# Filler matmuls that keep the TensorEngine busy at seven idle points across both blocks, with the waits that free their PSUM banks

A Trainium2 kernel in raw Bass, reviewed for correctness before it was run.

## The reference

~~~python
import numpy as np
import jax
import jax.numpy as jnp
def _softmax(x, axis=-1):
    return jax.nn.softmax(x, axis=axis)
def _gelu(x):
    return jax.nn.gelu(x, approximate=True)
def _silu(x):
    return jax.nn.silu(x)
def _sigmoid(x):
    return jax.nn.sigmoid(x)
def _layernorm(x, axis=-1, eps=1e-05):
    m = jnp.mean(x, axis=axis, keepdims=True)
    v = jnp.var(x, axis=axis, keepdims=True)
    return (x - m) / jnp.sqrt(v + eps)
def _scatter_add(tgt, idx, src, axis=0):
    return tgt.at[idx].add(src)
def _segment_sum(src, seg, n):
    return jax.ops.segment_sum(src, seg, n)
kernel_name = 'mk_adj_ffn_d2_adj_r2_ffb9df'
def setup_inputs(seed: int=0):
    np.random.seed(seed)
    _w = jnp.asarray
    def _rec_inputs():
        import jax
        import jax.numpy as jnp
        _gk = jax.random.key(seed)
        x = -0.0005207 + 1.001 * jax.random.normal(jax.random.fold_in(_gk, 1), (2048, 128), jnp.float32)
        _w = (1.0 + jnp.arange(2048, dtype=jnp.float32)) ** (-0.5)
        _w = _w / _w.mean()
        _pij = jnp.clip(0.00390625 * _w[:, None] * _w[None, :], 0.0, 1.0)
        _a = jax.random.uniform(jax.random.fold_in(_gk, 2), (2048, 2048)) < _pij
        _a = jnp.logical_or(_a, jnp.eye(2048, dtype=bool))
        _af = _a.astype(jnp.float32)
        adj = _af
        return (x, adj)
    x, adj = _rec_inputs()
    def _L0_gnn_setup():
        import jax, jax.numpy as jnp
        import numpy as np
        N = 4096
        D_IN = 128
        D_OUT = 128
        key = jax.random.key(seed)
        k_x, k_a, k_w, k_bias = jax.random.split(key, 4)
        x = jax.random.normal(k_x, (N, D_IN), dtype=jnp.float32)
        A_shape = jax.random.randint(k_a, (N, N), 0, 2).astype(jnp.float32)
        A_shape = A_shape.at[jnp.arange(N), jnp.arange(N)].set(1.0)
        lim = 1.0 / np.sqrt(D_IN)
        W = jax.random.uniform(k_w, (D_OUT, D_IN), jnp.float32, -lim, lim)
        bias = jax.random.uniform(k_bias, (D_OUT,), jnp.float32, -lim, lim)
        b = jnp.ones((1,), dtype=jnp.float32)
        return {'x': x, 'A_shape': A_shape, 'W': W, 'bias': bias, 'b': b}
    _L0_gnn_all = _L0_gnn_setup()
    _L0_gnn_in = {k: v for k, v in _L0_gnn_all.items() if k in ('W', 'bias', 'b')}
    del _L0_gnn_all
    def _L0_ffn_setup():
        import jax, jax.numpy as jnp
        import numpy as np
        D_MODEL = 128
        N_EXPERTS = 16
        HIDDEN = 256
        SCALE = 0.02
        key = jax.random.key(seed)
        ks = jax.random.split(key, 5)
        x = jax.random.normal(ks[0], (4, 4096, D_MODEL), dtype=jnp.float32)
        gate_w = jax.random.normal(ks[1], (D_MODEL, N_EXPERTS), dtype=jnp.float32) * SCALE
        gate_b = jnp.zeros((N_EXPERTS,), dtype=jnp.float32)
        w1 = jax.random.normal(ks[2], (N_EXPERTS, D_MODEL, HIDDEN), dtype=jnp.float32) * SCALE
        w2 = jax.random.normal(ks[3], (N_EXPERTS, D_MODEL, HIDDEN), dtype=jnp.float32) * SCALE
        w3 = jax.random.normal(ks[4], (N_EXPERTS, HIDDEN, D_MODEL), dtype=jnp.float32) * SCALE
        return {'x': x, 'gate_w': gate_w, 'gate_b': gate_b, 'w1': w1, 'w2': w2, 'w3': w3}
    _L0_ffn_all = _L0_ffn_setup()
    _L0_ffn_in = {k: v for k, v in _L0_ffn_all.items() if k in ('gate_w', 'gate_b', 'w1', 'w2', 'w3')}
    del _L0_ffn_all
    def _L1_gnn_setup():
        import jax, jax.numpy as jnp
        import numpy as np
        D_IN = 128
        D_ATTN = 64
        STEPS = 2
        TOP_P = 0.9
        TAU = 1.0
        LN_EPS = 1e-05
        N_NODES = 4096
        def _top_p_attention(X, W1, W2, W3):
            q = X @ W1.T @ W2.T
            k = X @ W3.T
            logits = q @ k.T / TAU
            probs = jax.nn.softmax(logits, axis=-1)
            idx = jnp.argsort(-probs, axis=-1)
            sp = jnp.take_along_axis(probs, idx, axis=-1)
            cs = jnp.cumsum(sp, axis=-1)
            keep_sorted = cs - sp < TOP_P
            rows = jnp.arange(probs.shape[0])[:, None]
            mask = jnp.zeros(probs.shape, dtype=bool).at[rows, idx].set(keep_sorted)
            A = probs * mask
            return A / jnp.maximum(A.sum(-1, keepdims=True), 1e-12)
        key = jax.random.key(seed)
        ks = jax.random.split(key, 8)
        N, d, da, steps = (N_NODES, D_IN, D_ATTN, STEPS)
        X = jax.random.normal(ks[0], (N, d), dtype=jnp.float32)
        S = jax.random.uniform(ks[1], (N, N), dtype=jnp.float32)
        W1 = jax.random.normal(ks[2], (da, d), dtype=jnp.float32) / np.sqrt(d)
        W2 = jax.random.normal(ks[3], (da, da), dtype=jnp.float32) / np.sqrt(da)
        W3 = jax.random.normal(ks[4], (da, d), dtype=jnp.float32) / np.sqrt(d)
        U1 = jax.random.normal(ks[5], (steps, d, d), dtype=jnp.float32) / np.sqrt(d)
        U2 = jax.random.normal(ks[6], (steps, d, d), dtype=jnp.float32) / np.sqrt(d)
        ln_g = jnp.ones((d,), dtype=jnp.float32)
        ln_b = jnp.zeros((d,), dtype=jnp.float32)
        return {'X': X, 'S': S, 'W1': W1, 'W2': W2, 'W3': W3, 'U1': U1, 'U2': U2, 'ln_g': ln_g, 'ln_b': ln_b}
    _L1_gnn_all = _L1_gnn_setup()
    _L1_gnn_in = {k: v for k, v in _L1_gnn_all.items() if k in ('W1', 'W2', 'W3', 'U1', 'U2', 'ln_g', 'ln_b')}
    del _L1_gnn_all
    def _L1_ffn_setup():
        import math
        import jax, jax.numpy as jnp
        import numpy as np
        CAPACITY_FACTOR = 1.25
        TOP_K = 2
        LN_EPS = 1e-05
        def _layer_norm(x, gamma, beta):
            mu = jnp.mean(x, axis=-1, keepdims=True)
            var = jnp.var(x, axis=-1, keepdims=True)
            return (x - mu) * jax.lax.rsqrt(var + LN_EPS) * gamma + beta
        key = jax.random.key(seed)
        ks = jax.random.split(key, 4)
        B, S, D, F, E = (8, 2048, 128, 256, 8)
        x = jax.random.normal(ks[0], (B, S, D), dtype=jnp.float32)
        Wr = jax.random.normal(ks[1], (D, E), dtype=jnp.float32) / np.sqrt(D)
        br = jnp.zeros((E,), jnp.float32)
        W1 = jax.random.normal(ks[2], (E, D, F), dtype=jnp.float32) / np.sqrt(D)
        b1 = jnp.zeros((E, F), jnp.float32)
        W2 = jax.random.normal(ks[3], (E, F, D), dtype=jnp.float32) / np.sqrt(F)
        b2 = jnp.zeros((E, D), jnp.float32)
        gamma = jnp.ones((D,), jnp.float32)
        beta = jnp.zeros((D,), jnp.float32)
        return {'x': x, 'Wr': Wr, 'br': br, 'W1': W1, 'b1': b1, 'W2': W2, 'b2': b2, 'gamma': gamma, 'beta': beta}
    _L1_ffn_all = _L1_ffn_setup()
    _L1_ffn_in = {k: v for k, v in _L1_ffn_all.items() if k in ('Wr', 'br', 'W1', 'b1', 'W2', 'b2', 'gamma', 'beta')}
    del _L1_ffn_all
    return {'x': x, 'adj': adj, 'L0_gnn_W': _L0_gnn_in['W'], 'L0_gnn_bias': _L0_gnn_in['bias'], 'L0_gnn_b': _L0_gnn_in['b'], 'L0_ffn_gate_w': _L0_ffn_in['gate_w'], 'L0_ffn_gate_b': _L0_ffn_in['gate_b'], 'L0_ffn_w1': _L0_ffn_in['w1'], 'L0_ffn_w2': _L0_ffn_in['w2'], 'L0_ffn_w3': _L0_ffn_in['w3'], 'L1_gnn_W1': _L1_gnn_in['W1'], 'L1_gnn_W2': _L1_gnn_in['W2'], 'L1_gnn_W3': _L1_gnn_in['W3'], 'L1_gnn_U1': _L1_gnn_in['U1'], 'L1_gnn_U2': _L1_gnn_in['U2'], 'L1_gnn_ln_g': _L1_gnn_in['ln_g'], 'L1_gnn_ln_b': _L1_gnn_in['ln_b'], 'L1_ffn_Wr': _L1_ffn_in['Wr'], 'L1_ffn_br': _L1_ffn_in['br'], 'L1_ffn_W1': _L1_ffn_in['W1'], 'L1_ffn_b1': _L1_ffn_in['b1'], 'L1_ffn_W2': _L1_ffn_in['W2'], 'L1_ffn_b2': _L1_ffn_in['b2'], 'L1_ffn_gamma': _L1_ffn_in['gamma'], 'L1_ffn_beta': _L1_ffn_in['beta']}
def reference(x, adj, L0_gnn_W, L0_gnn_bias, L0_gnn_b, L0_ffn_gate_w, L0_ffn_gate_b, L0_ffn_w1, L0_ffn_w2, L0_ffn_w3, L1_gnn_W1, L1_gnn_W2, L1_gnn_W3, L1_gnn_U1, L1_gnn_U2, L1_gnn_ln_g, L1_gnn_ln_b, L1_ffn_Wr, L1_ffn_br, L1_ffn_W1, L1_ffn_b1, L1_ffn_W2, L1_ffn_b2, L1_ffn_gamma, L1_ffn_beta):
    import jax
    import jax.numpy as jnp
    def _L0_gnn_ref(x, A_shape, W, bias, b):
        import jax, jax.numpy as jnp
        import numpy as np
        N = 4096
        D_IN = 128
        D_OUT = 128
        y = jnp.linalg.norm(x, axis=-1, keepdims=True)
        A = x @ x.T / (y @ y.T)
        A = A * b
        A = jnp.tanh(A / 8.0) * 8.0
        A = jnp.exp(A) * A_shape
        A = A / jnp.sum(A, axis=-1, keepdims=True)
        x = A @ x
        return x @ W.T + bias
    def _L0_ffn_ref(x, gate_w, gate_b, w1, w2, w3):
        import jax, jax.numpy as jnp
        import numpy as np
        D_MODEL = 128
        N_EXPERTS = 16
        HIDDEN = 256
        SCALE = 0.02
        n_experts = w1.shape[0]
        logits = jnp.einsum('bsd,de->bse', x, gate_w) + gate_b
        probs = jax.nn.softmax(logits, axis=-1)
        top_probs, top_idx = jax.lax.top_k(probs, 2)
        top_probs = top_probs / jnp.sum(top_probs, axis=-1, keepdims=True)
        dispatch = jnp.sum(jax.nn.one_hot(top_idx, n_experts, dtype=x.dtype) * top_probs[..., None], axis=-2)
        h1 = jnp.einsum('bsd,edh->bseh', x, w1)
        h2 = jnp.einsum('bsd,edh->bseh', x, w2)
        hidden = jax.nn.silu(h1) * h2
        expert_out = jnp.einsum('bseh,eho->bseo', hidden, w3)
        return jnp.einsum('bseo,bse->bso', expert_out, dispatch)
    def _L1_gnn_ref(X, S, W1, W2, W3, U1, U2, ln_g, ln_b):
        import jax, jax.numpy as jnp
        import numpy as np
        D_IN = 128
        D_ATTN = 64
        STEPS = 2
        TOP_P = 0.9
        TAU = 1.0
        LN_EPS = 1e-05
        N_NODES = 4096
        def _top_p_attention(X, W1, W2, W3):
            q = X @ W1.T @ W2.T
            k = X @ W3.T
            logits = q @ k.T / TAU
            probs = jax.nn.softmax(logits, axis=-1)
            idx = jnp.argsort(-probs, axis=-1)
            sp = jnp.take_along_axis(probs, idx, axis=-1)
            cs = jnp.cumsum(sp, axis=-1)
            keep_sorted = cs - sp < TOP_P
            rows = jnp.arange(probs.shape[0])[:, None]
            mask = jnp.zeros(probs.shape, dtype=bool).at[rows, idx].set(keep_sorted)
            A = probs * mask
            return A / jnp.maximum(A.sum(-1, keepdims=True), 1e-12)
        N = X.shape[0]
        R = S + jnp.eye(N, dtype=X.dtype)
        R = R / R.sum(-1, keepdims=True)
        Z = jnp.zeros_like(X)
        Xf = X
        Xa = X
        for n in range(STEPS):
            A = _top_p_attention(Xa, W1, W2, W3)
            Xf = R @ Xf
            Xa = A @ Xa
            Z = Z + Xf @ U1[n].T + Xa @ U2[n].T
        h = X + Z
        mu = h.mean(-1, keepdims=True)
        var = jnp.mean((h - mu) ** 2, axis=-1, keepdims=True)
        return (h - mu) / jnp.sqrt(var + LN_EPS) * ln_g + ln_b
    def _L1_ffn_ref(x, Wr, br, W1, b1, W2, b2, gamma, beta):
        import math
        import jax, jax.numpy as jnp
        import numpy as np
        CAPACITY_FACTOR = 1.25
        TOP_K = 2
        LN_EPS = 1e-05
        def _layer_norm(x, gamma, beta):
            mu = jnp.mean(x, axis=-1, keepdims=True)
            var = jnp.var(x, axis=-1, keepdims=True)
            return (x - mu) * jax.lax.rsqrt(var + LN_EPS) * gamma + beta
        B, S, D = x.shape
        E = Wr.shape[1]
        N = B * S
        K = TOP_K
        logits = jnp.mean(x, axis=1) @ Wr + br
        routing_weights = jax.nn.softmax(logits, axis=-1)
        capacity = float(math.ceil(N * CAPACITY_FACTOR / E))
        expected_loads = routing_weights.sum(axis=0) * (N / B)
        scale = jnp.where(expected_loads > capacity, capacity / expected_loads, 1.0)
        routing_weights = jax.nn.softmax(routing_weights * scale, axis=-1)
        rw_tok = jnp.broadcast_to(routing_weights[:, None, :], (B, S, E)).reshape(N, E)
        top_w, top_i = jax.lax.top_k(rw_tok, K)
        top_w = jax.nn.softmax(top_w, axis=-1)
        xf = x.reshape(N, D)
        h = jax.nn.gelu(jnp.einsum('nd,edf->enf', xf, W1) + b1[:, None, :], approximate=False)
        y = jnp.einsum('enf,efd->end', h, W2) + b2[:, None, :]
        w_dense = jnp.zeros((N, E), x.dtype).at[jnp.arange(N)[:, None], top_i].add(top_w)
        out = jnp.einsum('ne,end->nd', w_dense, y).reshape(B, S, D)
        out = _layer_norm(out + x, gamma, beta)
        return out
    x = x + _L0_gnn_ref(_layernorm(x, axis=-1), adj, L0_gnn_W, L0_gnn_bias, L0_gnn_b)
    x = x + _L0_ffn_ref(_layernorm(x, axis=-1)[None], L0_ffn_gate_w, L0_ffn_gate_b, L0_ffn_w1, L0_ffn_w2, L0_ffn_w3)[0]
    x = x + _L1_gnn_ref(_layernorm(x, axis=-1), adj, L1_gnn_W1, L1_gnn_W2, L1_gnn_W3, L1_gnn_U1, L1_gnn_U2, L1_gnn_ln_g, L1_gnn_ln_b)
    x = x + _L1_ffn_ref(_layernorm(x, axis=-1)[None], L1_ffn_Wr, L1_ffn_br, L1_ffn_W1, L1_ffn_b1, L1_ffn_W2, L1_ffn_b2, L1_ffn_gamma, L1_ffn_beta)[0]
    return x
_drawn_inputs = setup_inputs
def setup_inputs(seed=0):
    import zlib
    import numpy as np
    out = dict(_drawn_inputs(seed))
    spreads = {'L0_ffn_gate_b': (0.0, 2.0),
     'L1_gnn_ln_g': (1.0, 0.2),
     'L1_gnn_ln_b': (0.0, 0.1),
     'L1_ffn_br': (0.0, 0.1),
     'L1_ffn_b1': (0.0, 0.516),
     'L1_ffn_b2': (0.0, 0.351),
     'L1_ffn_gamma': (1.0, 0.2),
     'L1_ffn_beta': (0.0, 0.1)}
    factors = {'L0_ffn_gate_w': 13.52}
    for name, (base, spread) in spreads.items():
        noise = np.random.default_rng([zlib.crc32(name.encode()), seed]).standard_normal(out[name].shape)
        drawn = base * np.exp(spread * noise) if base else spread * noise
        out[name] = jnp.asarray(drawn.astype(out[name].dtype))
    for name, factor in factors.items():
        out[name] = (out[name] * factor).astype(out[name].dtype)
    return out
~~~

## The kernel before

This version passed the check below.

Parts that the change does not touch are left out, as marked.

~~~python
import math
from contextlib import ExitStack
import concourse.bass as bass
from concourse import mybir
ALU = mybir.AluOpType
ACT = mybir.ActivationFunctionType
F32 = mybir.dt.float32
BF16 = mybir.dt.bfloat16
I32 = mybir.dt.int32
U32 = mybir.dt.uint32
AX_X = mybir.AxisListType.X
P = 128
N = 2048
D = 128
NT = N // P
CH = 512
NC = N // CH
TPC = CH // P
LN_EPS = 1e-5
class Chain:
    def __init__(self, eng, sem):
        self.eng, self.sem, self.base, self.n = eng, sem, 0, 0
# ... lines 23 to 30 left out
    def enter(self, i, per):
        self.outer, self.per = self.n, per
        self.base = i * per + self.outer
        self.n = 0
    def leave(self, times):
        assert self.n == self.per, f"the loop's body marks {self.n}"
        self.base, self.n = 0, self.outer + times * self.per
def bcast(ap, shape):
    return ap.to_broadcast(shape)
def build(nc, x, adj, L0_gnn_W, L0_gnn_bias, L0_gnn_b, L0_ffn_gate_w, L0_ffn_gate_b, L0_ffn_w1,
# ... lines 41 to 43 left out
    with ExitStack() as ctx:
        def sb(name, shape, dt=F32):
            return ctx.enter_context(nc.sbuf_tensor(name, shape, dt))
        def sem(name):
            return ctx.enter_context(nc.semaphore(name))
# ... lines 49 to 67 left out
        bank = ctx.enter_context(nc.psum_tensor("bank", [P, 8, CH], F32))
# ... lines 69 to 80 left out
        MAGIC = 1597463007.0
# ... lines 82 to 105 left out
        PR = 2 * CH
        EB = 4
        AHEAD = 3
        NP = NT // 2
        NQ = NC * NP
        slots_lo, e1, e2, pm, acc, yT, wraw, wT = carve(
            4 * CH * TPC // 2, 2 * PR, EB * PR, 4 * PR, PR, CH, D, D)
        slot = [v.bitcast(BF16).rearrange("p (s n) -> p s n", s=TPC) for v in
                [slots_lo[:, k * 2 * CH:(k + 1) * 2 * CH] for k in range(4)] +
                [w[:, k * 2 * CH:(k + 1) * 2 * CH] for w in (kk, qq) for k in range(2)]]
        NS = len(slot)
        wn = xa2
# ... lines 118 to 138 left out
        E, H = L0_ffn_w1.shape[0], L0_ffn_w1.shape[2]
        HC = H // P
        SB = 2 * P
        MB = (2 * N + E * (SB - 1)) // SB
        MAXB = N // SB
        NB = 4
        W = D + 4
# ... lines 146 to 156 left out
        def part(n):
            at[0] += n
            assert at[0] <= 3 * NT * D // 2
            return room[:, at[0] - n:at[0]]
        xgT, gatew, gateb, upper = part(CH), part(E), part(E), part(P)
        gl = part(NT * E).rearrange("p (t e) -> p t e", t=NT)
        m8 = part(NT * 8).rearrange("p (t e) -> p t e", t=NT)
# ... lines 164 to 172 left out
        gsm = part(4 * NT).rearrange("p (k t) -> p k t", k=4)
        iotai, iotaf, first_row = part(MB).bitcast(I32), part(MB), part(E)
        tab = part(8 * E).rearrange("p (k e) -> p k e", k=8)
        rows_m = part(6 * MB).rearrange("p (k m) -> p k m", k=6)
        pos = part(2 * NT).bitcast(U32).rearrange("p (k t) -> p k t", k=2)
        block_e, block_at = part(MB).bitcast(I32), part(MB).bitcast(I32)
        tail_at = part(E).bitcast(I32)
        cmp_ = acc[:, 0:MB * E]
        cnt3 = yT[:, 0:E * MAXB].rearrange("p (e j) -> p e j", e=E)
        (TOK, E0, W0, DW) = range(D, W)
        xg = xa2[:, :, :].rearrange("p t d -> p (t d)")[:, 0:2 * TPC * W].rearrange("p (t d) -> p t d", t=2 * TPC)
        REG = N + SB
        xs_dram = nc.dram_tensor("xs_scratch", (E * REG + SB, W), F32).ap()
        ys_dram = nc.dram_tensor("ys_scratch", (2 * N + MB * SB, D), F32).ap()
# ... lines 187 to 190 left out
        trashi = part(2).bitcast(I32)
        dest = part(2 * MB).bitcast(U32).rearrange("p (m a) -> p m a", m=MB)
        k1, t1, dest0 = (part(4).rearrange("p (k a) -> p k a", k=2) for _ in range(3))
        w_ready = sem("b_w_ready")
# ... lines 195 to 203 left out
             "ld_g", "ln_ready", "xg_ready", "xT_done", "xT_out", "gl_done", "l21", "e21", "oh_ready",
             "rank_done", "pos_ready", "block_ready", "at_ready", "tail_ready", "rsum_done", "rsum_out",
             "rsum_in"))
        b_ld, b_xld, b_st = ([sem(f"{v}{k}") for k in range(NB)] for v in ("b_ld", "b_xld", "b_st"))
        b_got = [sem(f"b_got{c}") for c in range(NC)]
        zeroed = sem("zeroed")
        (t_done, t_out, h_done, sil_done, g_ready, d_done, y_out, b_x) = (sem("b_" + v) for v in (
            "t_done", "t_out", "h_done", "sil_done", "g_ready", "d_done", "y_out", "x_done"))
        DA = L1_gnn_W1.shape[0]
        STEPS = L1_gnn_U1.shape[0]
        raws = big[:, 8192:8192 + 3 * P + 2 * STEPS * D]
        raw, raw1, raw2 = (raws[:, k * P:(k + 1) * P] for k in range(3))
        rawU = raws[:, 3 * P:].rearrange("p (k d) -> p k d", k=2 * STEPS)
        wkk = small
        wqq = sb("wqq", [P, 2 * DA])
        UT = sb("UT", [P, 2 * STEPS, D])
        lng = sb("lng", [P, D])
        negb = sb("negb", [P, P], BF16)
        c_ld, c_ldg, c_wt, c_wt_out, c_id = (sem("c_" + v) for v in ("ld", "ldg", "wt", "wt_out", "id"))
        def load_y(eng, k):
            for j in range(NB):
                eng.wait_ge(b_st[j], 32 * ((MB - 1 - j) // NB + 1))
            rows = ys_dram[k * N:(k + 1) * N, :].rearrange("(p t) d -> p t d", t=NT)
            for c in range(NC):
                ts = slice(c * TPC, (c + 1) * TPC)
                eng.dma_start(yg[:, k, ts, :], rows[:, ts, :]).then_inc(b_got[c], 16)
        def pair_of(jp, c):
            return adjT[:, 2 * jp:2 * jp + 2, c * CH:(c + 1) * CH]
        def two(ap):
            return ap.rearrange("p (k n) -> p k n", k=2)
        with nc.Block() as block:
            @block.sync
            def _(sp):
                for c in range(NC):
                    sp.dma_start(res[:, c * TPC:(c + 1) * TPC, :],
                                 x.rearrange("(t p) d -> p t d", p=P)[:, c * TPC:(c + 1) * TPC, :]).then_inc(ld_x[c], 16)
                sp.dma_start(wraw, L0_gnn_W).then_inc(ld_w, 16)
                sp.dma_start(biasb, bcast(L0_gnn_bias.rearrange("(a n) -> a n", a=1), [P, D])).then_inc(ld_bias, 16)
                sp.dma_start(gatew, L0_ffn_gate_w).then_inc(ld_g, 16)
                sp.dma_start(gateb, bcast(L0_ffn_gate_b.rearrange("(a n) -> a n", a=1), [P, E])).then_inc(ld_g, 16)
                def load(m):
                    k = m % NB
                    e = bass.ds(sp.value_load(block_e[0:1, m:m + 1], min_val=0, max_val=E - 1), 1)
                    if m >= NB:
                        sp.wait_ge(d_done, m - NB + 1)
                    sp.dma_start(wb1[:, k, :], L0_ffn_w1[e].rearrange("a p h -> (a p) h")).then_inc(b_ld[k], 16)
                    sp.dma_start(wb2[:, k, :], L0_ffn_w2[e].rearrange("a p h -> (a p) h")).then_inc(b_ld[k], 16)
                    sp.dma_start(wb3[:, k, :, :], L0_ffn_w3[e].rearrange("a (c p) d -> (a p) c d", p=P)
                                 ).then_inc(b_ld[k], 16)
                sp.wait_ge(tail_set, 1)
                sp.wait_ge(adj_ld[NS - 1], 16 * (NC * NC // NS))
                zero_rows(sp, slice(E * REG, E * REG + SB)).then_inc(zeroed, 16)
                sp.wait_ge(tail_ready, 1)
                for e in range(0, E, 2):
                    zero_tail(sp, e)
                sp.wait_ge(block_ready, 1)
                for m in range(MB):
                    load(m)
                def row(v):
                    return bcast(v.rearrange("(a n) -> a n", a=1), [P, D])
                sp.dma_start(raw[0:DA, :], L1_gnn_W3).then_inc(c_ld, 16)
# ... lines 265 to 274 left out
            def _(pool):
                def load(u):
                    c, q = divmod(u, NC)
                    if u >= NS:
                        pool.wait_ge(tr_done, 2 * (u - NS) + 2)
                    pool.dma_start(slot[u % NS], adj[c * CH:(c + 1) * CH, q * CH:(q + 1) * CH].rearrange(
                        "(s p) n -> p s n", p=P)).then_inc(adj_ld[u % NS], 16)
                load(0)
                ch = Chain(pool, ach_p)
                ch.mark(nc.gpsimd.memset(ident[:, :], 0.0))
                ch.link(nc.gpsimd.memset(identb[:, :], 0.0))
                for m in (ident, identb):
                    nc.gpsimd.affine_select(out=m[:, :], in_=m[:, :], compare_op=ALU.not_equal, fill=1.0, base=0,
                                            pattern=[[-1, P]], channel_multiplier=1).then_inc(consts, 1)
# ... lines 289 to 291 left out
                for u in range(1, NS):
                    load(u)
                nc.gpsimd.iota(iotai, pattern=[[1, MB]], base=0, channel_multiplier=0).then_inc(consts, 1)
                nc.gpsimd.iota(toki, pattern=[[1, NT]], base=0, channel_multiplier=NT).then_inc(consts, 1)
                nc.gpsimd.iota(trashi, pattern=[[1, 2]], base=N, channel_multiplier=2).then_inc(consts, 1)
# ... lines 297 to 320 left out
                nc.gpsimd.affine_select(out=negb[:, :], in_=negb[:, :], compare_op=ALU.not_equal, fill=-1.0, base=0,
                                        pattern=[[-1, P]], channel_multiplier=1).then_inc(c_id, 1)
                pool.wait_ge(rsum_done, NC)
                for t in range(NT):
                    d = adjT[:, t, t * P:(t + 1) * P]
                    nc.gpsimd.tensor_tensor(d, d, identb[:, :], ALU.add).then_inc(c_id, 1)
                for m in range(MB):
                    pool.wait_ge(y_out, 2 * m + 2)
                    pool.wait_ge(dest_ready, m + 1)
                    for a in range(2):
# ... lines 331 to 333 left out
            def _(dve):
# ... lines 335 to 443 left out
                def take_wnT(c):
                    dve.wait_ge(wnT_done, c + 1)
                    nc.vector.tensor_copy(xnT[:, c * CH:(c + 1) * CH], bank[:, 5, :]).then_inc(wnT_out, 1)
                take_wnT(1)
                take_wnT(2)
# ... lines 449 to 554 left out
            def _(act):
# ... lines 556 to 582 left out
                act.wait_ge(wnT_done, 1)
                nc.scalar.activation(xnT[:, 0:CH], bank[:, 5, :], ACT.Copy).then_inc(wnT_out, 1)
                take_adjT(0)
                xn_of(range(0, TPC), 1)
# ... lines 587 to 636 left out
                def take_y(m):
# ... lines 638 to 641 left out
                    for a in range(2):
                        nc.scalar.activation(yb[:, m % NB, a, :], bank[:, 6 + m % 2, a * P:(a + 1) * P], ACT.Copy,
                                             scale=wy[:, m % NB, a:a + 1]).then_inc(y_out, 1)
                act.wait_ge(at_ready, 1)
                for k in range(2):
# ... lines 647 to 680 left out
            def _(pe):
# ... lines 682 to 711 left out
                def gather(q):
# ... lines 713 to 720 left out
                    for k in range(2):
                        jt = 2 * p + k
                        mm = nc.tensor.matmul(bank[:, 4 + c % 2, :], xn[:, jt, :], pm[:, q % 4, k * CH:(k + 1) * CH],
                                              start=(jt == 0), stop=(jt == NT - 1))
                    mm.then_inc(pm_used, 1)
                def finish(c):
# ... lines 727 to 729 left out
                    for t in range(TPC):
                        for k in range(2):
                            mm = nc.tensor.matmul(bank[:, 7, t:t + 1], acc[:, k * CH + t * P:k * CH + (t + 1) * P],
                                                  ones[:, 0:1], start=(k == 0), stop=(k == 1))
                    mm.then_inc(sum_done, 1)
                    pe.wait_ge(yT_out, c + 1)
                    for t in range(TPC):
                        mm = nc.tensor.matmul(bank[:, 4 + c % 2, t * P:(t + 1) * P], yT[:, t * P:(t + 1) * P], wT,
                                              start=True, stop=True)
                    mm.then_inc(proj_done, 1)
                def turn_x(c):
# ... lines 741 to 745 left out
                def gate_logits(c):
# ... lines 747 to 750 left out
                    for i in range(TPC):
                        mm = nc.tensor.matmul(bank[:, 7, (i + 1) * E:(i + 2) * E], xgT[:, i * P:(i + 1) * P], gatew,
                                              start=True, stop=True)
                    mm.then_inc(gl_done, 1)
                def rank(c):
# ... lines 756 to 760 left out
                    nc.tensor.matmul(bank[:, 7, P:P + TPC * E], upper, flat(ohs, c * TPC, (c + 1) * TPC),
                                     start=True, stop=False)
                    mm = nc.tensor.matmul(bank[:, 7, P:P + TPC * E], ones[:, :], flat(cum, c * TPC, (c + 1) * TPC),
                                          start=False, stop=True)
                    if last:
                        mm = nc.tensor.matmul(bank[:, 7, P + TPC * E:P + (TPC + 1) * E], ones[:, :], cum[:, NT, :],
                                              start=True, stop=True)
                    mm.then_inc(rank_done, 1)
                pe.wait_ge(consts, 2)
# ... lines 770 to 777 left out
                for q in range(NQ):
# ... lines 779 to 781 left out
                    if q == 5:
                        pe.wait_ge(ld_g, 32)
                        pe.wait_ge(consts, 4)
                        nc.tensor.matmul(bank[:, 7, 0:E], ones[:, :], gatew, start=True, stop=True).then_inc(csum_done, 1)
                    if q == 3:
                        pe.wait_ge(ld_w, 16)
# ... lines 788 to 803 left out
                def add_rows(c):
                    for jt in range(NT):
                        mm = nc.tensor.matmul(bank[0:1, c, :], onesb[:, 0:1], adjT[:, jt, c * CH:(c + 1) * CH],
                                              start=(jt == 0), stop=(jt == NT - 1))
                    mm.then_inc(rsum_done, 1)
# ... lines 809 to 822 left out
                def down(m):
                    pe.wait_ge(g_ready, m + 1)
                    if m >= 2:
                        pe.wait_ge(y_out, 2 * m - 2)
                    for a in range(2):
                        for c in range(HC):
# ... lines 829 to 832 left out
                pe.wait_ge(rsum_out, NC)
                turn(0)
                for m in range(MB):
                    if m + 1 < MB:
                        turn(m + 1)
                    pe.wait_ge(t_out, m + 1)
                    pe.wait_ge(b_ld[m % NB], 48 * (m // NB + 1))
                    if m >= 2:
                        pe.wait_ge(g_ready, m - 1)
                    for w, b in ((wb1, 2), (wb2, 4)):
                        for c in range(HC):
                            mm = nc.tensor.matmul(bank[:, b + m % 2, c * SB:(c + 1) * SB], w[:, m % NB, c * P:(c + 1) * P],
                                                  xsT[:, m % 2, :], start=True, stop=True)
                    mm.then_inc(h_done, 1)
                    if m:
                        down(m - 1)
                down(MB - 1)
                pe.wait_ge(c_ld, 16 * (3 + 2 * STEPS))
                nc.tensor.transpose(bank[:, 4, 0:DA], raw[0:DA, :], ident[0:DA, 0:DA]).then_inc(c_wt, 1)
                nc.tensor.transpose(bank[0:DA, 5, 0:DA], raw2[0:DA, 0:DA], ident[0:DA, 0:DA]).then_inc(c_wt, 1)
                for k in range(2 * STEPS):
                    mm = nc.tensor.transpose(bank[:, 3, k * D:(k + 1) * D], rawU[:, k, :], ident[:, :])
                mm.then_inc(c_wt, 1)
                pe.wait_ge(c_wt_out, 2)
                nc.tensor.matmul(bank[:, 2, 0:DA], raw1[0:DA, :], raw2[0:DA, DA:2 * DA], start=True, stop=True
                                 ).then_inc(c_wt, 1)
                for t in range(NT):
                    mm = nc.tensor.matmul(bank[:, 1, t:t + 1], kk[0:1, t * P:(t + 1) * P], ones[0:1, 0:1],
                                          start=True, stop=True)
                mm.then_inc(rsum_done, 1)
        TOP_P = 0.9
        G = 2
        NG = NT // G
        GW = G * P
        NSEG = (8, 16)
        ROUNDS = (4, 5)
        EXACT = 40
        SLACK = 1e-6
        OCTAVE = 2.0 ** 23
        ONE = 127.0 * OCTAVE
        FIRST = -6.0
        SLOPE = 0.7
        REACH = 40.0
        assert STEPS == 2
        (prob, mk, MT) = carve(2 * G * N, G * N, NT * GW)
        prob = prob.rearrange("p (b s n) -> p b s n", b=2, s=G)
        mk = mk.rearrange("p (s n) -> p s n", s=G)
        ranks = MT[:, 0:N]
        MT = MT.rearrange("p (j i) -> p j i", j=NT)
        low = hacc[:, :, :].rearrange("p t d -> p (t d)")
        h = xn
        w_ = xnT[:, :].rearrange("p (t d) -> p t d", t=NT)
        I8 = mybir.dt.int8
        waste0 = mk[:, 0, :].bitcast(I8).rearrange("p (s k n) -> p s k n", s=G, k=2)
        waste1 = UT[:, :, :].rearrange("p k d -> p (k d)").bitcast(I8)
        def tries(g, s, k):
            return 4 + 8 * (g - 1) + 2 * (2 * k + s) if g else 2 * s + k
        tv = sb("tv", [P, G, 8 * max(ROUNDS)])
        cand = sb("cand", [P, 2, G, 64])
        cand1 = cand[:, :, :, :].rearrange("p b s n -> p (b s n)").rearrange("p (s n) -> p s n", s=G)
        top = sb("top", [P, G, 8 * max(ROUNDS)])
# ... lines 894 to 897 left out
        Z = sb("Z", [P, 2, G])
# ... lines 899 to 918 left out
        (l_done, nm_ready, p_ready, m_ready, f_ready, flags_up, flags_sum, tq_done, mt_out, pv_done, rx_done, rx_added,
         xa_out, ab_done, ab_part, ab_fin, w_done, sp_done, sp_part, tried, counted, c_ready, found, u_done, u_act,
         u_dve, add_done) = names(
            "c", "l_done", "nm_ready", "p_ready", "m_ready", "f_ready", "flags_up", "flags_sum", "tq_done", "mt_out",
            "pv_done", "rx_done", "rx_added", "xa_out", "ab_done", "ab_part", "ab_fin", "w_done", "sp_done", "sp_part",
            "tried", "counted", "c_ready", "found", "u_done", "u_act", "u_dve", "add_done")
        KB = ((4, 5, 6, 7), (0, 1, 2, 3))
        QB = ((0, 4, 5, 6), (0, 4, 5, 6))
        LAST = (3, 7)
        UB = (7, 5, 6)
        WB = (4, 6)
        WU = [7, 4, 7, 4, 7, 4, 4, 4]
        RXG = (4, 4, 5, 5, 6, 6, 7, 7)
        PV_FIRST = [k + 1 < RXG[k] + k % 2 for k in range(NG)]
# ... lines 933 to 937 left out
        ED, HD = L1_ffn_W1.shape[0], L1_ffn_W1.shape[2]
        HCD = HD // P
        CAPACITY = float(math.ceil(N * 1.25 / ED))
# ... lines 941 to 963 left out
        FIRST_TILES = (NG - 1) * G
        EARLY = 2 * TPC
        XS = [(0, 4), (4, 8), (8, 12), (12, FIRST_TILES), (FIRST_TILES, NT)]
        XB = (0, 1, 2, 3, 4)
        def flat_parts(j, q):
            return parts[:, j, q * TPC:(q + 1) * TPC, :].rearrange("p t d -> p (t d)")
        def chunk_of(ap, c):
            return ap[:, c * CH:(c + 1) * CH]
        def tile_of(ap, t):
            return ap[:, t * P:(t + 1) * P]
        with nc.Block() as block:
# ... lines 975 to 997 left out
            def _(pool):
# ... lines 999 to 1004 left out
                for q in range(NC):
                    ts = slice(q * TPC, (q + 1) * TPC)
                    hB = xa2[:, ts, :]
                    pool.wait_ge(ab_part, 3 * q + 3)
                    pool.wait_ge(flags_up, 2 * (q + 1))
                    nc.gpsimd.tensor_tensor(hB, hB, parts[:, 0, ts, :], ALU.subtract)
# ... lines 1011 to 1130 left out
            def _(dve):
# ... lines 1132 to 1245 left out
                def take_w(u):
                    dve.wait_ge(rx_done, u + 1)
                    dve.wait_ge(ab_part, 3 * NC)
                    if u == 6:
                        dve.wait_ge(u_act, NC + 1)
# ... lines 1251 to 1282 left out
                def group(n, g):
                    b, gg = g % 2, n * NG + g
                    R8 = 8 * ROUNDS[n]
                    SEG = N // NSEG[n]
# ... lines 1287 to 1342 left out
                    TV = tv[:, :, 0:R8]
# ... lines 1344 to 1443 left out
                dve.wait_ge(c_xT, n * NC + NC)
                nc.vector.tensor_copy(xnT[:, N - CH:N - GW], bank[:, LAST[0], 0:GW]).then_inc(c_xT_v, 1)
                dve.wait_ge(c_kk, n * NC + NC)
                nc.vector.tensor_copy(kk[:, N - CH:N - GW], bank[:, LAST[0], 0:GW]).then_inc(c_kk_v, 1)
                since(first_max(1, NC))
                since(op(nc.vector.max(rm8[:, :], rm16[:, :])))
# ... lines 1450 to 1511 left out
                dve.wait_ge(d_ld, 96)
                dve.wait_ge(d_xT, len(XS) + 1)
                ch.link(nc.vector.tensor_tensor(r8[:, LG, :], bank[:, 0, 8:8 + ED], brb, ALU.add))
                ch.link(nc.vector.max(r8[:, MX, :], r8[:, LG, :]))
# ... lines 1516 to 1578 left out
            def _(act):
# ... lines 1580 to 1634 left out
                def take_ab(q):
                    act.wait_ge(ab_done, q + 1)
                    nc.scalar.activation(hacc[:, q * TPC:(q + 1) * TPC, :], ab_of(q)[:, :, 0, :], ACT.Copy
                                         ).then_inc(ab_part, 1)
                    nc.scalar.activation(parts[:, 0, q * TPC:(q + 1) * TPC, :], ab_of(q)[:, :, 1, :], ACT.Copy
                                         ).then_inc(ab_part, 1)
                    nc.scalar.activation(xa2[:, q * TPC:(q + 1) * TPC, :], ab_of(q)[:, :, 1, :], ACT.Copy
                                         ).then_inc(ab_part, 1)
                def take_part(half, j):
                    if half == 0 and j == 0:
# ... lines 1645 to 1762 left out
            def _(pe):
# ... lines 1764 to 1776 left out
                def make_kk(n, c):
                    nc.tensor.matmul(bank[:, KB[n][c], :], wkk[:, :], chunk_of(xnT, c), start=True, stop=True
                                     ).then_inc(c_kk, 1)
                def make_qq(n, c):
                    nc.tensor.matmul(bank[:, QB[n][c], :], wqq[:, :], chunk_of(xnT, c), start=True, stop=True
                                     ).then_inc(c_qq, 1)
                def logits(n, g, s, ready=None, chunks=range(NC)):
                    T = (n * NG + g) * G + s
                    if T:
                        pe.wait_ge(p_ready, T)
                    for c in chunks:
# ... lines 1788 to 1790 left out
                        nc.tensor.matmul(bank[:, c, :], qq[lo:lo + DA, (g * G + s) * P:(g * G + s + 1) * P],
                                         kk[lo:lo + DA, c * CH:(c + 1) * CH], start=True, stop=True
                                         ).then_inc(l_done, 1)
                def rx_tile(b, i, t):
                    for jt in range(NT):
                        for k in range(3):
                            mm = nc.tensor.matmul(bank[:, b, i * P:(i + 1) * P], adjT[:, jt, t * P:(t + 1) * P],
                                                  parts[:, k, jt, :], start=(jt == 0 and k == 0),
                                                  stop=(jt == NT - 1 and k == 2))
                    return mm
                def rx_first(u):
                    if u == 0:
                        pe.wait_ge(c_id, NT + 1)
                        pe.wait_ge(ab_fin, NC)
                        pe.wait_ge(c_kk_a, 2 + 4)
# ... lines 1806 to 1822 left out
                def make_ab(q):
                    if q >= 2:
                        pe.wait_ge(ab_part, 3 * (q - 1))
                    if q == 2:
                        pe.wait_ge(c_qq_v, 2)
                        pe.wait_ge(c_qq_a, 2)
                    b = 4 + 2 * (q % 2)
                    for i in range(TPC):
                        o = (i % 2) * STEPS * D
                        mm = nc.tensor.matmul(bank[:, b + i // 2, o:o + STEPS * D], tile_of(xnT, q * TPC + i),
                                              UT[:, 0:STEPS, :].rearrange("p k d -> p (k d)"), start=True, stop=True)
                    mm.then_inc(ab_done, 1)
                def less_w(half, j):
# ... lines 1836 to 1838 left out
                    for i in range(2):
# ... lines 1840 to 1842 left out
                        mm = nc.tensor.matmul(bank[:, WB[i], :], ident[:, :],
                                              xnT[:, q * CH:(q + 1) * CH], start=True, stop=(j == 0))
                        for k in range(j):
                            mm = nc.tensor.matmul(bank[:, WB[i], :], negb[:, :],
# ... lines 1847 to 1854 left out
                            pe.wait_ge(m_ready, gg + 1)
                        if gg or k >= 2:
                            pe.wait_ge(mt_out, gg * 4 * G + k - 1)
                        for j in range(4):
                            jt = 4 * q + j
                            mm = nc.tensor.transpose(bank[:, 5 + q % 2, j * P:(j + 1) * P],
                                                     mk[:, s, jt * P:(jt + 1) * P], ident[:, :])
                        mm.then_inc(tq_done, 1)
                def pv(n, g, s):
                    gg = n * NG + g
                    pe.wait_ge(mt_out, gg * 4 * G + 4 * (s + 1))
                    if s == 0:
                        if n == 0 and g:
                            pe.wait_ge(xa_out, G * g)
                        if n and g == 0:
                            pe.wait_ge(w_done, G * 5 + 1)
                        if n and g:
                            pe.wait_ge(add_done, G * g)
                    src = xa2 if n else h
                    for jt in range(NT):
                        mm = nc.tensor.matmul(bank[:, 7, s * P:(s + 1) * P], MT[:, jt, s * P:(s + 1) * P],
                                              src[:, jt, :], start=(jt == 0), stop=(jt == NT - 1))
                    mm.then_inc(pv_done, 1)
                def flag_sum(gg):
                    pe.wait_ge(flags_up, 2 * (gg + 1))
                    pe.wait_ge(mt_out, gg * 4 * G)
                    if gg == NG:
                        pe.wait_ge(u_act, NC)
                    nc.tensor.matmul(bank[0:1, 5, 0:2 * G], ones[:, 0:1], fl[:, :], start=True, stop=True
                                     ).then_inc(flags_sum, 1)
                for c in range(NC):
                    turn_x(0, c)
                for c in range(NC):
                    pe.wait_ge(c_xT_a if c % 2 else c_xT_v, c // 2 + 1)
                    make_kk(0, c)
                    if c == 0:
                        make_qq(0, c)
                def ready0(c):
                    if c == 0:
                        pe.wait_ge(c_qq_v, 1)
                    pe.wait_ge(c_kk_v if c % 2 else c_kk_a, c // 2 + 1)
                logits(0, 0, 0, ready0)
                make_ab(0)
                make_ab(1)
                logits(0, 0, 1)
                pe.wait_ge(ab_part, 6)
                for c in range(1, NC):
                    make_qq(0, c)
                logits(0, 1, 0)
                make_ab(2)
                make_ab(3)
                logits(0, 1, 1)
                flag_sum(0)
                for g in range(1, NG):
                    turn_mk(0, g - 1, range(2))
                    if g + 1 < NG:
                        logits(0, g + 1, 0)
                    else:
                        pe.wait_ge(p_ready, NG * G)
                        make_kk(1, 0)
                    turn_mk(0, g - 1, range(2, 4))
                    if g == NG - 1:
                        make_kk(1, 1)
                    turn_mk(0, g - 1, range(4, 8))
                    if g % 2 and g > 1:
                        turn_x(1, g // 2 - 1)
                    pv(0, g - 1, 0)
                    if g + 1 < NG:
                        logits(0, g + 1, 1)
                    else:
                        pe.wait_ge(c_xT_a, 2 + 3)
                        make_kk(1, 2)
                        pe.wait_ge(c_kk_a, 2 + 1)
                        make_qq(1, 0)
                    flag_sum(g)
                    pv(0, g - 1, 1)
                turn_mk(0, NG - 1, range(8))
                for s in range(G):
                    pv(0, NG - 1, s)
                def ready1(c):
                    if c == 0:
                        pe.wait_ge(c_qq_a, 2 + 1)
                    pe.wait_ge(c_kk_a, 2 + c + 1)
                    if c == 3:
# ... lines 1939 to 1947 left out
                for i, b in enumerate(LAST):
                    pe.wait_ge(c_xT_a if i else c_xT_v, 2 + (4 if i else 1))
                    o = N - CH + i * GW
                    nc.tensor.matmul(bank[:, b, 0:GW], wkk[:, :], xnT[:, o:o + GW], start=True, stop=True
                                     ).then_inc(c_kk, 1)
                def u_quad(p):
                    for k in range(2):
# ... lines 1955 to 1963 left out
                        for i in range(TPC):
                            mm = nc.tensor.matmul(bank[:, UB[j % 3], i * P:(i + 1) * P], tile_of(xnT, p * TPC + i),
                                                  UT[:, STEPS + k, :], start=True, stop=True)
                        mm.then_inc(u_done, 1)
                def turn_h(i):
                    a, e = XS[i]
                    if i == len(XS) - 1:
                        pe.wait_ge(add_done, NT)
                    for t in range(a, e):
# ... lines 1973 to 1994 left out
                rx_first(5)
                flag_sum(NG)
                for g in range(1, NG + 1):
                    if g in (3, 4):
                        pe.wait_ge(sp_part, 6 * (g - 2))
                    turn_mk(1, g - 1, range(2))
                    if g + 1 < NG:
                        logits(1, g + 1, 1)
                    turn_mk(1, g - 1, range(2, 8))
                    if g == 1:
                        rx_first(6)
                    for k in range(0, NG, 2):
                        if RXG[k] == g:
                            rx(k)
                    pv(1, g - 1, 0)
                    if g + 2 < NG:
                        logits(1, g + 2, 0)
                    pv(1, g - 1, 1)
                    if g == 1:
                        rx_first(7)
                    if g in (2, 3):
                        for j in range(3):
                            less_w(g - 2, j)
                    for k in range(1, NG, 2):
                        if RXG[k] == g:
                            rx(k)
                    if g == NG - 1:
                        pe.wait_ge(p_ready, 2 * NG * G)
                        turn_h(0)
                        turn_h(1)
                    if g < NG:
                        flag_sum(NG + g)
                for i in range(2, len(XS)):
                    turn_h(i)
                pe.wait_ge(d_xT_out, NC + 1)
                pe.wait_ge(d_ld, 96)
                pe.wait_ge(d_meanb, 1)
                nc.tensor.matmul(bank[:, 0, 8:8 + ED], meanb, wr, start=True, stop=True).then_inc(d_xT, 1)
                def up(c):
                    for u in range(2 * HCD):
                        v = c * 2 * HCD + u
                        if v >= 4:
                            pe.wait_ge(d_hid, v - 3)
                        nc.tensor.matmul(bank[:, v % 4, :], dw1[:, u // HCD, (u % HCD) * P:(u % HCD + 1) * P],
                                         xnT[:, c * CH:(c + 1) * CH], start=True, stop=True).then_inc(d_h, 1)
                pe.wait_ge(d_w1, 4)
                up(0)
                pe.wait_ge(d_w2, 2)
                for c in range(NC):
                    if c + 1 < NC:
                        up(c + 1)
                    pe.wait_ge(d_hid, (c + 1) * 2 * HCD)
                    for t in range(TPC):
                        for u in range(2 * HCD):
                            mm = nc.tensor.matmul(bank[:, 4 + c, t * P:(t + 1) * P], hid[:, c % 2, u, t * P:(t + 1) * P],
                                                  dw2s[:, u // HCD, u % HCD, :], start=(u == 0), stop=(u == 2 * HCD - 1))
                    mm.then_inc(d_y, 1)
_INS = ("x", "adj", "L0_gnn_W", "L0_gnn_bias", "L0_gnn_b", "L0_ffn_gate_w", "L0_ffn_gate_b", "L0_ffn_w1", "L0_ffn_w2",
        "L0_ffn_w3", "L1_gnn_W1", "L1_gnn_W2", "L1_gnn_W3", "L1_gnn_U1", "L1_gnn_U2", "L1_gnn_ln_g", "L1_gnn_ln_b",
        "L1_ffn_Wr", "L1_ffn_br", "L1_ffn_W1", "L1_ffn_b1", "L1_ffn_W2", "L1_ffn_b2", "L1_ffn_gamma", "L1_ffn_beta")
def kernel(**inputs):
    import concourse.bacc as bacc
    import numpy as np
    from concourse.bass_utils import run_bass_kernel_spmd
    nc = bacc.Bacc("TRN2", target_bir_lowering=False, num_devices=1)
    arrays, args = {}, []
    for name in _INS:
        a = np.ascontiguousarray(inputs[name])
        arrays[f"in_{name}_dram"] = a
        args.append(nc.dram_tensor(f"in_{name}_dram", a.shape, mybir.dt.from_np(a.dtype), kind="ExternalInput").ap())
    out = nc.dram_tensor("out_dram", (N, D), F32, kind="ExternalOutput").ap()
    build(nc, *args, out)
    r = run_bass_kernel_spmd(nc, [arrays], core_ids=[0])
    return r.results[0]["out_dram"]
~~~

## The change

The change fills the TensorEngine's long idle gaps with matmuls whose results are discarded, so that its clock gate does not fall back to half rate before the next real burst. A helper `keep_busy(b, times)` multiplies `identb` by a slice of `adjT` into a PSUM bank that is free at that point. It is called at the end of the first block, at the start of the second, around the first attention group, and around the last transposes and routing of the final FFN. Waits on `y_out`, `c_id` and `ab_part` are added where the chosen bank or operand could still be in use.

~~~diff
--- before.py
+++ after.py
@@ -230,8 +230,11 @@
         def pair_of(jp, c):
             return adjT[:, 2 * jp:2 * jp + 2, c * CH:(c + 1) * CH]
         def two(ap):
             return ap.rearrange("p (k n) -> p k n", k=2)
+        def keep_busy(b, times):
+            for _ in range(times):
+                nc.tensor.matmul(bank[:, b, :], identb[:, :], adjT[:, 0, 0:CH], start=True, stop=True)
         with nc.Block() as block:
             @block.sync
             def _(sp):
                 for c in range(NC):
@@ -859,8 +862,11 @@
                 for t in range(NT):
                     mm = nc.tensor.matmul(bank[:, 1, t:t + 1], kk[0:1, t * P:(t + 1) * P], ones[0:1, 0:1],
                                           start=True, stop=True)
                 mm.then_inc(rsum_done, 1)
+                pe.wait_ge(y_out, 2 * MB)
+                pe.wait_ge(c_id, NT + 1)
+                keep_busy(7, 18)
         TOP_P = 0.9
         G = 2
         NG = NT // G
         GW = G * P
@@ -1881,8 +1887,9 @@
                     if gg == NG:
                         pe.wait_ge(u_act, NC)
                     nc.tensor.matmul(bank[0:1, 5, 0:2 * G], ones[:, 0:1], fl[:, :], start=True, stop=True
                                      ).then_inc(flags_sum, 1)
+                keep_busy(7, 14)
                 for c in range(NC):
                     turn_x(0, c)
                 for c in range(NC):
                     pe.wait_ge(c_xT_a if c % 2 else c_xT_v, c // 2 + 1)
@@ -1902,10 +1909,13 @@
                     make_qq(0, c)
                 logits(0, 1, 0)
                 make_ab(2)
                 make_ab(3)
+                pe.wait_ge(ab_part, 3 * 3)
+                keep_busy(4, 13)
                 logits(0, 1, 1)
                 flag_sum(0)
+                keep_busy(4, 12)
                 for g in range(1, NG):
                     turn_mk(0, g - 1, range(2))
                     if g + 1 < NG:
                         logits(0, g + 1, 0)
@@ -2021,12 +2031,15 @@
                     if g == NG - 1:
                         pe.wait_ge(p_ready, 2 * NG * G)
                         turn_h(0)
                         turn_h(1)
+                        keep_busy(2, 20)
                     if g < NG:
                         flag_sum(NG + g)
-                for i in range(2, len(XS)):
+                for i in range(2, len(XS) - 1):
                     turn_h(i)
+                keep_busy(6, 34)
+                turn_h(len(XS) - 1)
                 pe.wait_ge(d_xT_out, NC + 1)
                 pe.wait_ge(d_ld, 96)
                 pe.wait_ge(d_meanb, 1)
                 nc.tensor.matmul(bank[:, 0, 8:8 + ED], meanb, wr, start=True, stop=True).then_inc(d_xT, 1)
@@ -2036,8 +2049,9 @@
                         if v >= 4:
                             pe.wait_ge(d_hid, v - 3)
                         nc.tensor.matmul(bank[:, v % 4, :], dw1[:, u // HCD, (u % HCD) * P:(u % HCD + 1) * P],
                                          xnT[:, c * CH:(c + 1) * CH], start=True, stop=True).then_inc(d_h, 1)
+                keep_busy(6, 24)
                 pe.wait_ge(d_w1, 4)
                 up(0)
                 pe.wait_ge(d_w2, 2)
                 for c in range(NC):
~~~

## The check

The check is the build for the chip, then a run in the instruction-level simulator with its race detector on. The run must end, and the outputs must be finite and agree with the reference within bounds. The ways it can end:

A. it passes
B. a data race: two accesses to the same memory (SBUF, PSUM or DRAM) that nothing orders, a PSUM bank conflict among them
C. a semaphore race: a wait that different increments can meet, or an increment or clear that is not ordered with a wait and can change what the wait sees
D. deadlock or hang: instructions wait on each other for ever, whether the build finds the cycle, the simulator stops, or the run times out
E. NaN or inf turns up in an output or on the way
F. wrong values: finite, but they differ from the reference by more than the check allows
G. a read of memory that was never written or still holds another tile's data, or an access out of bounds
H. the build refuses the kernel: no space, an operand or instruction that the hardware rules do not allow, or a check of the builder such as low-precision accumulation
I. the chip stops the program with an error

## The review, before the run

Each filler writes a whole 2 KiB bank on 128 partitions with `start=True` and reads `identb` and `adjT[:, 0, 0:CH]`. Nothing reads its result. The risks are a bank still being read, an operand being written, and a new wait that closes a cycle.

**Bank 7, end of the first block.** The expert outputs alternate over banks `6 + m % 2`. MB = (4096 + 16·255)//256 = 31, and ScalarE adds two to `y_out` per m. `pe.wait_ge(y_out, 2 * MB)` is therefore the full count of 62, and every read of banks 6 and 7 is over. Older tenants of bank 7 (`csum`, softmax sums, gate logits, ranks) lie below column 208, and `down(1)` already overwrote them. The late weight transposes and row sums use banks 1 to 5.

**Operand `adjT`, first block.** GpSimd adds the identity to `adjT[:, t, t*P:(t+1)*P]`, and t = 0 lies inside the slice read here. Those 16 increments plus one for `negb` make `c_id` = NT + 1, exactly the new wait. GpSimd's wait just before the adds is `rsum_done >= NC`, which `add_rows` supplies earlier. No cycle.

**Bank 7, start of the second block.** Its last writer is the TensorEngine itself. `make_kk(0, 3)` writes it later in the same queue. Safe.

**Bank 4, first group.** `make_ab(2)` fills banks 4 and 5. `take_ab` increments `ab_part` three times per q, all on ScalarE, so `3 * 3` means q = 2 has been read. q = 3 sits in banks 6 and 7. The `make_qq` tenant of bank 4 was released by the `c_qq_v`/`c_qq_a` waits in `make_ab(2)`. After `flag_sum(0)`, which uses bank 5, bank 4 still has no reader.

**Could that wait hang?** It stands before `logits(0, 1, 1)`. It would deadlock if ScalarE placed `take_ab(2)` after the exponential of tile 3. The ScalarE order is not shown. `make_ab(2)` and `make_ab(3)` stand on the TensorEngine between the logits of tiles 2 and 3, so ScalarE most likely drains q = 2 before tile 3. This is a doubt, but a small one.

**Bank 2, g = 7.** `pe.wait_ge(p_ready, 2 * NG * G)` = 32 covers all logits. Reuse of banks 0 to 3 between tiles already relied on `p_ready` alone. `turn_h(0)` and `turn_h(1)` use banks 0 and 1. `turn_h(2)` overwrites bank 2 later in program order.

**Bank 6, end.** `turn_mk` used it last. `pv(1, 7, 1)` waited for `mt_out >= 15*8 + 8` = 128, the full count. `less_w` in bank 6 was closed by `sp_part >= 12`. The next user is `bank[:, 4 + c, ...]` with c = 2, after both fillers.

**Moved code.** `turn_h(len(XS) - 1)` remains last of the five, so `d_xT` counts are unchanged. The fillers increment nothing.

**PSUM accumulation.** Per the Trainium skill's page "PSUM — Partial Sum Buffer", `start=True` clears the bits of the entire bank. No accumulation group is open in the chosen bank at any call. The TensorEngine's matmul writes to these banks land in issue order, as the existing accumulations already assume.

**Shapes and dtypes.** The stationary operand is 128×128 bf16 and the moving operand has 512 columns. `add_rows` already multiplies `adjT` by `onesb`. The output is fp32 and one bank wide.

**Least trusted place.** The fillers after `rx(7)` read `adjT` when its real use has ended. If a hidden allocation for the last FFN (`dw1`, `hid`, the `d_ld` loads) reuses the front of `adjT`, those reads race with its writes. The visible carves reuse other tensors, such as `big`, `kk`, `qq`, `xn` and `xa2`, and nothing shown writes `adjT` in the second block. The allocation lines themselves are not shown, so this stays open.

Chances: A 0.78, B 0.11, C 0.01, D 0.05, E 0.01, F 0.02, G 0.01, H 0.01, I 0.00.

Forecast: A

## The result

The version passed the check. It also gave the right result on a Trainium2 chip.

## An earlier try

An earlier version of this change failed with a data race:

~~~text
RaceCondition: Single-core race (core 0)
READ(adjT) without proper synchronization with prior op WRITE(adjT) which is Pool instruction #72, but this READ is only synchronized with Pool instructions through #70.
Prior Instruction I-884 :  PL TensorTensor wait:S[b_rsum_done]>=4 out=[dt.bfloat16@adjT_set:[[32768, 128], [1, 128]]] in=[dt.bfloat16@adjT_set:[[32768, 128], [1, 128]], dt.bfloat16@identb_set:[[128, 128], [1, 128]]] op=AluOpType.add  update:S[c_id]++1
Current Instruction I-4984 :  PE Matmult wait:S[b_y_out]>=62 out=[dt.float32@bank_set+3584:[[4096, 128], [1, 512]]] in=[dt.bfloat16@adjT_set:[[32768, 128], [1, 512]], dt.bfloat16@identb_set:[[128, 128], [1, 128]]] start_tensor_calc=True stop_tensor_calc=True tile_size=(128, 128) tile_position=(0, 0) 
~~~

From that version to this one:

~~~diff
--- before.py
+++ after.py
@@ -858,18 +858,19 @@
                 mm.then_inc(c_wt, 1)
                 pe.wait_ge(c_wt_out, 2)
                 nc.tensor.matmul(bank[:, 2, 0:DA], raw1[0:DA, :], raw2[0:DA, DA:2 * DA], start=True, stop=True
                                  ).then_inc(c_wt, 1)
                 for t in range(NT):
                     mm = nc.tensor.matmul(bank[:, 1, t:t + 1], kk[0:1, t * P:(t + 1) * P], ones[0:1, 0:1],
                                           start=True, stop=True)
                 mm.then_inc(rsum_done, 1)
                 pe.wait_ge(y_out, 2 * MB)
+                pe.wait_ge(c_id, NT + 1)
                 keep_busy(7, 18)
         TOP_P = 0.9
         G = 2
         NG = NT // G
         GW = G * P
         NSEG = (8, 16)
         ROUNDS = (4, 5)
         EXACT = 40
         SLACK = 1e-6
~~~

## Which parts matter

Each of these was run through the same check:

- the change without its part at lines 863 to 863 (from `TOP_P = 0.9`) of the kernel before: passed the check
- the change without its part at lines 1906 to 1908 (from `logits(0, 1, 1)`) of the kernel before: passed the check

## Why

The fillers discard their results, but each one still reads `identb` and `adjT[:, 0, 0:CH]` and writes a whole PSUM bank. Every call therefore needs the operand's last write and the bank's last read behind it.

**`adjT` at the end of the first block.** The earlier try decides this place. It had `pe.wait_ge(y_out, 2 * MB)` but not `pe.wait_ge(c_id, NT + 1)`, and the filler's read raced with a Pool add.

The reported add writes the first 128 columns of `adjT` with no offset and carries `S[b_rsum_done]>=4`. It is the t = 0 trip of `d = adjT[:, t, t * P:(t + 1) * P]`, and the only one of the 16 adds that overlaps the slice read. `rsum_done` makes GpSimd wait for the TensorEngine; it does not make the TensorEngine wait for GpSimd. `y_out` counts ScalarE work and, as the report shows, did not cover the add.

The new wait supplies the return edge. One increment comes from `negb` and 16 from the adds, which makes NT + 1 = 17. That is the count `rx_first` already used before its own reads of `adjT`. A wait of 1, met by `negb` alone, would have left the race in place (not run).

**Bank 7, same place.** Expert outputs go to `bank[:, 6 + m % 2, ...]` and ScalarE adds two to `y_out` per m. MB is 31, so the wait is 62; the report prints `S[b_y_out]>=62`. All ScalarE reads of the expert outputs in banks 6 and 7 are then over.

**Bank 4 in the first group.** `make_ab(2)` fills banks 4 and 5, and `take_ab` adds three to `ab_part` per q. The wait for `3 * 3` places the filler after the copies of q = 2. Without it the filler would race with those copies and could replace the products (not run). The full version ran to its end, so the wait closes no cycle with ScalarE.

**Banks 2 and 6 near the end.** `keep_busy(2, 20)` follows `pe.wait_ge(p_ready, 2 * NG * G)`, which is 32 and covers every logits tile. `keep_busy(6, 34)` follows `pv(1, 7, 1)`, whose wait is `mt_out` at 15·8 + 8 = 128, so every transposed mask has been copied out. The last `less_w` use of bank 6 lies behind `sp_part` at 12. The next user shown is `bank[:, 4 + c, ...]` with c = 2, later on the TensorEngine. The fillers increment nothing and `turn_h(len(XS) - 1)` stays last, so the `d_xT` counts hold.

**The runs with a part left out.** Each part removes fillers together with the waits that guard them, so a pass says nothing about whether those fillers need the waits. The first run does show one thing. `keep_busy(7, 14)` at the head of the second block passes without the `y_out` and `c_id` waits before it, so something else orders it. The boundary between the two `nc.Block()` regions is the likely cause, but no printed line confirms it.

**Not settled.** No run removed the `y_out` wait alone or the `ab_part` wait alone. Whether a smaller `c_id` count would do is not run.

## On a chip

The version also gave the right result on a Trainium2 chip, so correctness was seen there once. What neither result shows is the purpose of the change: the Trainium skill's page "TensorE: Matmul & The Clock Gate" says the array falls back to half rate after an idle window of about 3.4 µs, but no timing is shown, so whether 12 to 34 fillers per gap keep it at full rate is not known.

## The review in hindsight

The forecast was right. The deciding step was "t = 0 lies inside the slice read here", followed by the count of `c_id` to NT + 1. That is exactly the pair of accesses the earlier try raced on, and the review matched the new wait to it. It also saw that `rsum_done` runs from the TensorEngine to GpSimd and used this to rule out a cycle; the same direction is why `rsum_done` could not serve as the guard.

One argument was loose. For bank 7 at the start of the second block the review wrote "Its last writer is the TensorEngine itself" and called that safe. The last writer is not the whole question; the last reader on another engine counts too. The `y_out` wait before the first-block filler already answered it, and the run without that part shows that something else orders the place as well.

The two doubts it kept, a later reuse of `adjT` and the ScalarE order around `take_ab`, are closed by the passing run.

## What to carry to other kernels

A semaphore that makes the other engine wait for this one does not order the reverse direction; the earlier try here failed on just that. The Trainium skill's page on PSUM asks for guarding by bank and quadrant, so a full-bank filler must be ordered after the accesses of every earlier tenant of the bank, in all quadrants. When a run leaves out a guard together with the access it guards, its pass says nothing about whether that access needed the guard.
